# A change to a kernel

A Trainium2 kernel in Tile. Each change is traced through the code before it is run; then its result is given, and at the end why.

## The kernel

This version passes the check below. Parts that the changes do not touch are left out, as marked.

~~~python
from contextlib import ExitStack
import concourse.bass as bass
import concourse.tile as tile
from concourse import mybir
from concourse.masks import make_identity
from concourse._compat import with_exitstack
F32 = mybir.dt.float32
FR = mybir.dt.float32r
F16 = mybir.dt.float16
BF16 = mybir.dt.bfloat16
I32 = mybir.dt.int32
AF = mybir.ActivationFunctionType
OP = mybir.AluOpType
AX = mybir.AxisListType
P = 128
EPS = 1e-5
MAGIC = 1.5 * 2.0**23
# ... lines 18 to 23 stand in the diff
    tc: tile.TileContext,
    x: bass.AP,
    src: bass.AP,
    dst: bass.AP,
    edge_weight: bass.AP,
    wencT: bass.AP,
    benc: bass.AP,
    wdecT: bass.AP,
    bdec: bass.AP,
    conv: bass.AP,
    linT: bass.AP,
# ... lines 35 to 37 left out
):
    nc = tc.nc
    N, D = x.shape
    E = src.shape[0]
    EMB = conv.shape[0]
    T = 125
    NT = N // T
    KD = D // P
    EC = EMB // T
    CH = 2 * T
    NCH = N // CH
    HALF = D // 2
    GS = 5
    NG = N // GS
    NB = NG // T
    GRAN = 8
    WIN = P
    NW = (E - WIN) // GRAN + 1
# ... lines 56 to 62 stand in the diff
    dram = ctx.enter_context(tc.tile_pool(name="dram", bufs=1, space=bass.MemoryType.DRAM))
    ps_acc = ctx.enter_context(tc.tile_pool(name="ps_acc", bufs=4, space=bass.MemoryType.PSUM))
    ps_t = ctx.enter_context(tc.tile_pool(name="ps_t", bufs=2, space=bass.MemoryType.PSUM))
    ps_oh = ctx.enter_context(tc.tile_pool(name="ps_oh", bufs=2, space=bass.MemoryType.PSUM))
    class Slots:
        def __init__(self, tag, n):
            self.tag = tag
            self.free = list(range(n))
            self.of = {}
        def tile(self, shape, dtype, name):
            i = self.free.pop(0)
            t = mem.tile(shape, dtype, tag=f"{self.tag}{i}", name=name)
            self.of[name] = i
            return t
        def give(self, *names):
            for name in names:
                self.free.append(self.of.pop(name))
    big = Slots("big", N_BIG)
    mid = Slots("mid", N_MID)
    win = dram.tile([NW, 3, WIN], F32, name="win")
    x1_d = dram.tile([NT, P, D], F32, name="x1_d")
    c_d = dram.tile([NT, P, N], BF16, name="c_d")
# ... lines 85 to 89 left out
        if m < n:
            nc.sync.dma_start(dst_[m:], src_[m:])
    wenc = []
    wenc_v = wencT.rearrange("(k p) e -> p k e", p=P)
    xs = {}
    def rows(a, t):
        return a[: min(P, N - t * T)]
# ... lines 97 to 102 stand in the diff
    for j, f in enumerate(wencf):
        nc.sync.dma_start(f, wenc_v[:, 2 * j : 2 * j + 2, :])
# ... lines 105 to 118 stand in the diff
    nc.scalar.activation(table, half_neg[:, 0:1], AF.Sigmoid)
    idle = const.tile([P, 512], BF16, name="idle")
    nc.vector.memset(idle, 0.0)
    warm = ps_oh.tile([P, 512], F32, tag="poh", name="warm")
    for _ in range(WARM):
        nc.tensor.matmul(warm, idle[:, :P], idle, start=True, stop=True)
    ident = const.tile([P, P], F32, name="ident")
    make_identity(nc, ident)
    ident_b = const.tile([P, P], BF16, name="ident_b")
    nc.vector.tensor_copy(ident_b, ident)
    ones_b = const.tile([P, 1], BF16, name="ones_b")
    nc.vector.memset(ones_b, 1.0)
    ones_f = const.tile([P, 1], F32, name="ones_f")
    nc.vector.memset(ones_f, 1.0)
    ints = mid.tile([P, 512], I32, "ints")
    nc.gpsimd.iota(ints[:, :NG], pattern=[[GS, NG]], base=0, channel_multiplier=0)
    thr = const.tile([P, NG], F16, name="thr")
    nc.vector.tensor_copy(thr, ints[:, :NG])
    nc.gpsimd.iota(ints[:, NG : NG + P], pattern=[[1, P]], base=0, channel_multiplier=0)
    cols = const.tile([P, P], BF16, name="cols")
    nc.vector.tensor_copy(cols, ints[:, NG : NG + P])
    nc.gpsimd.iota(
        ints[:T, NG + P : NG + P + NB], pattern=[[GS * T, NB]], base=0, channel_multiplier=GS
    )
    base_f = const.tile([T, NB], F32, name="base_f")
    nc.vector.tensor_copy(base_f, ints[:T, NG + P : NG + P + NB])
    mid.give("ints")
    def stats(xt, mv):
# ... lines 147 to 150 left out
    def root(mv, rs):
        ve = small.tile([T, 1], F32, name="ve")
        nc.vector.tensor_scalar_add(ve, mv[:, 1:2], EPS)
        nc.gpsimd.tensor_tensor(rs[:, 0:1], ve, half_neg[:T, 0:1], op=OP.pow)
    def shift(mv, rs):
        nc.vector.scalar_tensor_tensor(
            rs[:, 1:2], mv[:, 0:1], -1.0, rs[:, 0:1], op0=OP.mult, op1=OP.mult
        )
    def relu(to, xt, rs):
        nc.scalar.activation(to, xt, AF.Relu, bias=rs[:, 1:2], scale=rs[:, 0:1])
    def half_transposed(t, q, pool=ps_t, tag="pt"):
        hi, lo = hn[t // 2]
        at = slice(t % 2 * T, (t % 2 + 1) * T)
        p = pool.tile([P, 512], F32, tag=tag, name="pt")[:, : 4 * T].rearrange("p (k n) -> p k n", k=4)
        for k in range(4):
            kk = 4 * q + k
            nc.tensor.transpose(p[:, k, :], xs[t][:T, kk * P : (kk + 1) * P], ident[:T, :T])
        ks = slice(4 * q, 4 * q + 4)
        nc.scalar.copy(hi[:, ks, at], p)
        nc.vector.tensor_sub(lo[:, ks, at], p, hi[:, ks, at])
    hn = {}
    def begin_chunk(c):
        hn[c] = tuple(big.tile([P, KD, CH], FR, f"hn{s}{c}") for s in "hl")
    norms = {}
    def row_stats(t):
        norms[t] = tuple(small.tile([T, 2], F32, name=n) for n in ("mv", "rs"))
        stats(xs[t], norms[t][0])
        root(*norms[t])
    def normed(t):
        shift(*norms[t])
        relu(xs[t][:T], xs[t][:T], norms[t][1])
# ... lines 182 to 223 stand in the diff
                smp[:, h * nj : (h + 1) * nj].unsqueeze(2).to_broadcast([T, nj, NG // 2, 2]),
# ... lines 225 to 234 stand in the diff
        ps = ps_t.tile([P, 512], F32, tag="pt", name="pstart")
        for b in range(NB):
            for j in range(half):
                nc.tensor.matmul(
                    ps[:T, b : b + 1], c[:, j, b * T : (b + 1) * T], ones_b[:T],
                    start=(j == 0), stop=(j == half - 1),
                )
        big.give("cmp0", "cmp1")
        sf = const.tile([T, NB], F32, name="sf")
        row = const.tile([T, NB], I32, name="row")
        nc.vector.tensor_scalar(sf, ps[:T, :NB], -1.0, 0.0, op0=OP.add, op1=OP.max)
        nc.vector.tensor_scalar(row, sf, float(NW - 1), None, op0=OP.min)
        edges["row"] = row
    def edge_gather():
        row = edges["row"]
        ed = big.tile([T, NB, 3, WIN], F32, "ed")
        for b in range(NB):
            nc.gpsimd.indirect_dma_start(
                out=ed[:, b].rearrange("p f e -> p (f e)"), out_offset=None,
                in_=win.rearrange("r f e -> r (f e)"),
                in_offset=bass.IndirectOffsetOnAxis(ap=row[:, b : b + 1], axis=0),
            )
# ... lines 257 to 289 stand in the diff
        eb = const.tile([P, NG, 2], BF16, name="eb")
        ed4 = mid.tile([P, NG * 8], BF16, "ed4")
        ek = ed4[:, : NG * 2].rearrange("p (g z) -> p g z", z=2)
        ew = ed4[:, NG * 2 :].rearrange("p (g q z) -> p g q z", q=3, z=2)
        for b in range(NB):
            p = ps_t.tile([P, 5, T + 1], BF16, tag="pt", name=f"pe{b}")
            for f in range(5):
                nc.tensor.transpose(p[:, f, :T], f5[:, b, f, :], ident_b[:T, :T])
            gs = slice(b * T, (b + 1) * T)
            nc.vector.tensor_copy(eb[:, gs], p[:, 0, :T].unsqueeze(2).to_broadcast([P, T, 2]))
            nc.vector.tensor_copy(ek[:, gs], p[:, 1, :T].unsqueeze(2).to_broadcast([P, T, 2]))
            for q in range(3):
                nc.vector.tensor_copy(
                    ew[:, gs, q], p[:, 2 + q, :T].unsqueeze(2).to_broadcast([P, T, 2])
                )
        edges.update(eb=eb, ek=ek, ew=ew)
        mid.give("f5")
    def edge_count():
        hp = ps_t.tile([P, 4, T], F32, tag="pt", name="hp")
        nc.tensor.matmul(hp[:1, 0, 0:1], edges["hits"], ones_f[:T], start=True, stop=True)
        hit_i = const.tile([1, 1], I32, name="hit_i")
        nc.vector.tensor_copy(hit_i, hp[:1, 0, 0:1])
        edges["hit"] = hit_i
    A = {}
    C = {}
    degp = const.tile([T, NT, NT], F32, name="degp")
    M = GS * NT
    STEPS = CH // (PB * GS)
    built = []
    def one_hots(n):
        gs = slice(n * PB, (n + 1) * PB)
        eb, ek, ew = edges["eb"], edges["ek"], edges["ew"]
        t = mid.tile([P, PB * (P + 4 * M)], BF16, f"oh{n}")
        bo = t[:, : PB * P].rearrange("p (g b) -> p g b", g=PB)
        mv = t[:, PB * P :].rearrange("p (g q m) -> p g q m", g=PB, q=4)
        nc.vector.tensor_tensor(
            pairs(bo), pairs(cols).unsqueeze(1).to_broadcast([P, PB, P // 2, 2]),
            eb[:, gs].unsqueeze(2).to_broadcast([P, PB, P // 2, 2]), op=OP.is_equal,
        )
        nc.vector.tensor_tensor(
            pairs(mv[:, :, 0, :]), pairs(cols[:, :M]).unsqueeze(1).to_broadcast([P, PB, M // 2, 2]),
            ek[:, gs].unsqueeze(2).to_broadcast([P, PB, M // 2, 2]), op=OP.is_equal,
        )
        nc.vector.tensor_tensor(
            pairs(mv[:, :, 1:4, :]),
            pairs(mv[:, :, 0, :]).unsqueeze(2).to_broadcast([P, PB, 3, M // 2, 2]),
            ew[:, gs].unsqueeze(3).to_broadcast([P, PB, 3, M // 2, 2]), op=OP.mult,
        )
        built.append((n, bo, mv))
    def adjacency():
        n, bo, mv = built.pop(0)
        c, i = divmod(n, STEPS)
        if i == 0:
            A[c] = [big.tile([T, 2, m, CH], FR, f"A{c}_{q}") for q, (_, m) in enumerate(APARTS)]
        p = ps_oh.tile([P, 512], F32, tag="poh", name="poh")[:, : PB * 2 * M].rearrange(
            "p (g m) -> p g m", g=PB
        )
        for g in range(PB):
            left = bo[:, g, :]
            nc.tensor.matmul(
                p[:, g, :], left, mv[:, g, 0:2, :].rearrange("p q m -> p (q m)"),
                start=True, stop=False,
            )
            nc.tensor.matmul(p[:, g, M:], left, mv[:, g, 2, :], start=False, stop=False)
            nc.tensor.matmul(p[:, g, M:], left, mv[:, g, 3, :], start=False, stop=True)
        mid.give(f"oh{n}")
        v = p.rearrange("p g (w a d) -> p w a g d", w=2, d=GS)
        at = slice(i * PB * GS, (i + 1) * PB * GS)
        parts = [
            [v[:T, 1, a0 : a0 + m]]
            + [t[:, s, :, at].rearrange("p a (g d) -> p a g d", d=GS) for s in range(2)]
            for (a0, m), t in zip(APARTS, A[c])
        ]
        for whole, hi, lo in parts:
            nc.scalar.copy(hi, whole)
        per = T // (PB * GS)
        j, k = divmod(n, per)
        if k == 0:
            C[j] = mid.tile([P, NT, T], BF16, f"cnt{j}")
        nc.scalar.copy(
# ... lines 370 to 372 left out
        for whole, hi, lo in parts:
            nc.vector.tensor_sub(lo, whole, hi)
        if k == per - 1:
            nc.vector.tensor_add(C[j][:T, j, :], C[j][:T, j, :], ident_b[:T, :T])
            nc.vector.tensor_reduce(degp[:, :, j], C[j][:T], AX.X, OP.add)
            move(c_d[:, :, j * T : (j + 1) * T].rearrange("a p d -> p a d"), C[j])
            mid.give(f"cnt{j}")
    todo = list(range(NG // PB))
    owed = [0.0]
    def edge_work(n):
        owed[0] += n
        while owed[0] >= 1 - 1e-6 and (todo or built):
# ... lines 385 to 391 stand in the diff
        hf = mid.tile([T, CH], F32, f"hf{c}_{ec}")
        nc.scalar.activation(
            hf, p[:T, :CH], AF.Sigmoid, bias=benc_sb[:, ec : ec + 1], scale=1.0
        )
        nc.scalar.copy(hT[c][:, 0, ec, :], hf)
        nc.vector.tensor_sub(hT[c][:, 1, ec, :], hf, hT[c][:, 0, ec, :])
        mid.give(f"hf{c}_{ec}")
    def encode(c, between):
        hi, lo = hn[c]
        hT[c] = big.tile([T, 2, EC, CH], FR, f"hT{c}")
        def left(k, ec, s):
# ... lines 403 to 427 stand in the diff
        f = mid.tile([P, 1024], F32, f"{name}f")
        size = 1
        for w in view.shape[1:]:
            size *= w
        fv = f[:n, :size]
        if len(view.shape) == 3:
            fv = fv.rearrange("p (a b) -> p a b", a=view.shape[1])
        move(fv, view)
        if extra is not None:
            nc.sync.dma_start(f[n : n + 1, :size], extra.rearrange("(a b) -> a b", a=1))
            n += 1
        staged[name] = (f[:n, :size], n, size)
    def split(name, low):
        f, n, size = staged.pop(name)
        w = big.tile([n, 2, size], FR, name)
        nc.scalar.copy(w[:, 0], f)
        low.tensor_sub(w[:, 1], f, w[:, 0])
        mid.give(f"{name}f")
        return w
    def load_square(ap, name):
        v = ap.rearrange("(k p) e -> p k e", p=T)
        for j in range(2):
            load(T, v[:, 2 * j : 2 * j + 2, :], f"{name}{j}")
    def split_square(name):
        ws = [split(f"{name}{j}", nc.gpsimd) for j in range(2)]
        return lambda k, s: ws[k // 2][:, s, (k % 2) * EMB : (k % 2 + 1) * EMB]
    hl = {}
    h2 = {}
    def linear(c, lin, between):
        hl[c] = mid.tile([T, EC, CH], F32, f"hl{c}")
        for ec in range(EC):
            es = slice(ec * T, (ec + 1) * T)
            p = ps_acc.tile([P, 512], F32, tag="acc", name="plin")
            product(
                p[:T, :CH],
                [
                    ([lin(k, s)[:, es] for s in range(2)], [hT[c][:, s, k, :] for s in range(2)])
                    for k in range(EC)
                ],
            )
            nc.scalar.copy(hl[c][:, ec, :], p[:T, :CH])
            between()
    def convolve(c, cv, between):
        h2[c] = big.tile([T, 2, 2, EMB], FR, f"h2_{c}")
        for i in range(2):
            p = ps_acc.tile([P, 512], F32, tag="acc", name="pconv")
            ns = slice(i * T, (i + 1) * T)
            product(
                p[:T, :EMB],
                [
                    ([hT[c][:, s, k, ns] for s in range(2)], [cv(k, s) for s in range(2)])
# ... lines 479 to 481 left out
            nc.scalar.copy(h2[c][:, 0, i, :], p[:T, :EMB])
            nc.vector.tensor_sub(h2[c][:, 1, i, :], p[:T, :EMB], h2[c][:, 0, i, :])
            between()
        big.give(f"hT{c}")
    aggT = {}
    def aggregate(c, between):
        agg = aggT[c] = big.tile([T + 1, 2, EC, CH], FR, f"agg{c}")
        nc.gpsimd.memset(agg[96:, 0, 0, :].bitcast(F32), 1.0)
        nc.gpsimd.memset(agg[96:, 1, 0, :].bitcast(F32), 0.0)
        for ec in range(EC):
            es = slice(ec * T, (ec + 1) * T)
            p = ps_acc.tile([P, 512], F32, tag="acc", name="pagg")
            terms = []
            for (a0, n), t in zip(APARTS, A[c]):
                for a in range(n):
                    s_ = a0 + a
                    terms.append(
                        (
                            [h2[s_ // 2][:, s, s_ % 2, es] for s in range(2)],
# ... lines 501 to 507 stand in the diff
            nc.vector.tensor_sub(agg[:T, 1, ec], h, agg[:T, 0, ec])
# ... lines 509 to 588 stand in the diff
    for c in range(NCH):
        convolve(c, cv, lambda: edge_work(1))
    big.give("conv0", "conv1")
# ... lines 592 to 598 stand in the diff
        elif c == 2:
            load(T, wdec_v[:, 2, :], "wdec2")
            load(T, wdec_v[:, 3, :], "wdec3")
            load_x(0)
        elif c == 3:
            wdec.extend(split(f"wdec{k}", nc.gpsimd) for k in range(EC))
            load_x(1)
    big.give(*(f"h2_{c}" for c in range(NCH)))
    mid.give("ed4")
    dinv = const.tile([T, NT], F32, name="dinv")
    deg = const.tile([T, NT], F32, name="deg")
    nc.vector.tensor_reduce(deg, degp, AX.X, OP.add)
    nc.gpsimd.tensor_tensor(dinv, deg, half_neg[:T], op=OP.pow)
    nc.sync.dma_start(dinv_d.rearrange("(t p) -> p t", p=T), dinv)
    CPARTS = ((0, 4), (4, 4), (8, 2))
    ct, cr = {}, {}
    sc = const.tile([T, NT], F32, name="sc")
    def load_counts(c):
        for t in (2 * c, 2 * c + 1):
            cr[t] = mid.tile([P, N], BF16, f"cr{t}")
            move(cr[t], c_d[t])
    def begin_counts(c):
        ct[c] = [mid.tile([T, m, CH], FR, f"ct{c}_{q}") for q, (_, m) in enumerate(CPARTS)]
    def counts(c, n):
        i, q = divmod(n, 3)
        t = 2 * c + i
        k0, m = CPARTS[q]
        p = ps_t.tile([P, 4, 2 * T], BF16, tag="pt", name="pct")
        for k in range(m):
            nc.tensor.transpose(
                p[:T, k, :T], cr[t][:T, (k0 + k) * T : (k0 + k + 1) * T], ident_b[:T, :T]
            )
        nc.scalar.copy(ct[c][q][:, :, i * T : (i + 1) * T], p[:T, :m, :T])
    def bias_factor(t):
        sp = small.tile([T, 2], F32, name="sp")
        for q in range(2):
            junk = mid.tile([T, N // 2], F32, f"junk{t}_{q}")
            nc.vector.scalar_tensor_tensor(
                junk, cr[t][:T, q * (N // 2) : (q + 1) * (N // 2)], 1.0, dinv_b[q],
                op0=OP.mult, op1=OP.mult, accum_out=sp[:, q : q + 1],
            )
            mid.give(f"junk{t}_{q}")
        mid.give(f"cr{t}")
        nc.vector.tensor_add(sc[:, t : t + 1], sp[:, 0:1], sp[:, 1:2])
        nc.vector.tensor_scalar(
            sc[:, t : t + 1], sc[:, t : t + 1], dinv[:, t : t + 1], None, op0=OP.mult
        )
    rs2 = const.tile([T, NT, 2], F32, name="rs2")
    y, yf, w1 = {}, {}, []
    w1_v = w1T.rearrange("(k p) e -> p k e", p=P)
    b1_sb = mid.tile([T, D], F32, "b1")
    dinv_b = [mid.tile([T, N // 2], F32, f"dinv_b{q}") for q in range(2)]
    def low_of_y(t):
        nc.vector.tensor_sub(y[t][:, 1], yf[t], y[t][:, 0])
        mid.give(f"yf{t}")
    for t in range(NT):
# ... lines 655 to 657 left out
        for half in range(2):
            cs = slice(half * HALF, (half + 1) * HALF)
            p = ps_acc.tile([P, 512], F32, tag="acc", name="pdec")
            terms = []
            for k in range(EC):
                r = T + (k == 0)
                terms.append(
                    (
                        [aggT[c][:r, s, k, ns] for s in range(2)],
                        [wdec[k][:r, s, cs] for s in range(2)],
                    )
# ... lines 669 to 674 stand in the diff
        rs = rs2[:, t, :]
# ... lines 676 to 685 stand in the diff
        nc.scalar.copy(y[t][:, 0], yf[t])
        mid.give(f"x{t}")
        if i == 1:
            big.give(f"agg{c}")
        if t == 2:
            nc.sync.dma_start(b1_sb, b1.partition_broadcast(T))
            for q in range(2):
                nc.sync.dma_start(
                    dinv_b[q],
                    dinv_d[q * (N // 2) : (q + 1) * (N // 2)].partition_broadcast(T),
                )
# ... lines 697 to 737 stand in the diff
        for t in (2 * c, 2 * c + 1):
            r = mid.tile([P, D], F32, f"res{t}")
            move(rows(r, t), rows(x1_d[t], t))
            x1[t] = r[:T]
            nc.vector.scalar_tensor_tensor(
                x1[t], b1_sb, sc[:, t : t + 1], x1[t], op0=OP.mult, op1=OP.add
            )
        units = [(2 * c + i, half) for i in range(2) for half in range(2)]
        ps = {u: ps_acc.tile([P, 512], F32, tag="acc", name="pout") for u in units}
        def multiply(u, m):
            t, half = u
            for n, (i, j) in enumerate(PARTS):
                nc.tensor.matmul(
                    ps[u][:T, :], z[c][m // 2][:, i, m % 2, (t % 2) * T : (t % 2 + 1) * T],
                    w1[m][:, j, half * HALF : (half + 1) * HALF],
                    start=(m == 0 and n == 0), stop=(m == KD - 1 and n == 2),
                )
        more = c + 1 < NCH
        if more:
            begin_counts(c + 1)
        for m in range(KD // 2):
            for u in units:
                multiply(u, m)
            if more:
                counts(c + 1, m)
        for n, u in enumerate(units):
            t, half = u
            for m in range(KD // 2, KD):
                multiply(u, m)
            if more and n < 2:
                counts(c + 1, 4 + n)
            cs = slice(half * HALF, (half + 1) * HALF)
            nc.vector.scalar_tensor_tensor(
                x1[t][:, cs], ps[u][:T, :], dinv[:, t : t + 1], x1[t][:, cs],
                op0=OP.mult, op1=OP.add,
            )
            move(out[t * T : (t + 1) * T, cs], x1[t][:, cs])
        mid.give(*(f"res{2 * c + i}" for i in range(2)), *(f"z{c}_{q}" for q in range(KD // 2)))
    for c in range(NCH):
# ... lines 777 to 782 stand in the diff
            bias_factor(2 * c + 3)
    return nc.values_load(edges["hit"], min_val=0, max_val=E)
TABLES = 2
BLK = 8
EARLIER = 1024.0
@with_exitstack
def tile_any_edges(
    ctx: ExitStack,
# ... lines 791 to 793 left out
    dst: bass.AP,
# ... lines 795 to 799 left out
    conv: bass.AP,
    linT: bass.AP,
# ... lines 802 to 804 left out
):
    nc = tc.nc
    N, D = x.shape
    E = src.shape[0]
    EMB = conv.shape[0]
    NN = N * N
    NT = -(-N // P)
    KD = D // P
    EC = 4
# ... lines 814 to 816 left out
    node_tiles = [(t * P, min(P, N - t * P)) for t in range(NT)]
    node_chunks = [(t, node_tiles[t : t + 4]) for t in range(0, NT, 4)]
    const = ctx.enter_context(tc.tile_pool(name="const", bufs=1))
    small = ctx.enter_context(tc.tile_pool(name="small", bufs=3))
    dram = ctx.enter_context(tc.tile_pool(name="dram", bufs=1, space=bass.MemoryType.DRAM))
    ps_acc = ctx.enter_context(tc.tile_pool(name="ps_acc", bufs=4, space=bass.MemoryType.PSUM))
    ps_t = ctx.enter_context(tc.tile_pool(name="ps_t", bufs=2, space=bass.MemoryType.PSUM))
    ps_mm = ctx.enter_context(tc.tile_pool(name="ps_mm", bufs=2, space=bass.MemoryType.PSUM))
    tables = [dram.tile([NN + P, 2], F32, name=f"table{r}") for r in range(TABLES)]
    key_d = dram.tile([NC, P], F32, name="key_d")
    ident = const.tile([P, P], F32, name="ident")
    make_identity(nc, ident)
    eps = const.tile([P, 1], F32, name="eps")
    nc.vector.memset(eps, EPS)
    x1 = [const.tile([P, D], F32, name=f"x1_{t}") for t in range(NT)]
    hh = const.tile([P, EC * N + NT * EMB], F32, tag="hh", name="hh")
    hlT = hh[:EP, : EC * N].rearrange("p (c n) -> p c n", c=EC)
    h2 = hh[:, EC * N :].rearrange("p (t e) -> p t e", t=NT)
    wts = const.tile([P, KD * EMB + 2 * EC * EMB], F32, tag="wts", name="wts")
    wenc_sb = wts[:, : KD * EMB].rearrange("p (k e) -> p k e", k=KD)
    conv_sb = wts[:EP, KD * EMB : KD * EMB + EC * EMB].rearrange("p (k e) -> p k e", k=EC)
    lin_sb = wts[:EP, KD * EMB + EC * EMB :].rearrange("p (k e) -> p k e", k=EC)
    wdec_sb = const.tile([EP, EC, D], F32, name="wdec_sb")
    benc_sb = const.tile([EP, EC], F32, name="benc_sb")
    bias_d = const.tile([P, D], F32, tag="bias", name="bias_d")
    def layernorm_stats(t, pt, mv):
        st = small.tile([P, 2, 6], F32, name="st")
        for i in range(2):
            nc.vector.bn_stats(st[:pt, i, :], x1[t][:pt, i * HALF : (i + 1) * HALF])
        nc.vector.bn_aggr(mv, st[:pt])
    def layernorm_scale(n, m, mv, rs):
        nc.scalar.activation(rs[:n, :m, 0], mv[:n, :m, 1], AF.Sqrt, bias=eps[:n], scale=1.0)
        nc.vector.reciprocal(rs[:n, :m, 0], rs[:n, :m, 0])
        nc.vector.scalar_tensor_tensor(
            rs[:n, :m, 1], mv[:n, :m, 0], -1.0, rs[:n, :m, 0], op0=OP.mult, op1=OP.mult
        )
    with tc.tile_pool(name="first", bufs=2) as work, tc.tile_pool(name="edges", bufs=1) as ep:
        zeros = ep.tile([P, N], F32, name="zeros")
        nc.gpsimd.memset(zeros, 0.0)
        ndiff = ep.tile([P, P], I32, name="ndiff")
        nc.gpsimd.iota(ndiff, pattern=[[1, P]], base=0, channel_multiplier=-1)
        spare_i = ep.tile([P, 1], I32, name="spare_i")
        nc.gpsimd.iota(spare_i, pattern=[[0, 1]], base=NN, channel_multiplier=1)
        for r in range(TABLES):
            rows = tables[r][:NN, :].rearrange("(s d) c -> s (d c)", s=N)
            for t, (n0, pt) in enumerate(node_tiles):
                for i in range(2):
                    nc.scalar.dma_start(rows[n0 : n0 + pt, i * N : (i + 1) * N], zeros[:pt, :])
# ... lines 865 to 867 left out
        for c0 in range(0, NC, P):
# ... lines 869 to 871 left out
            for what, arr in (("s", src), ("d", dst)):
                e = work.tile([P, P], I32, tag=f"edge_{what}", name=f"edge_{what}{c0}")
# ... lines 874 to 881 left out
                ids.append(e)
            key = work.tile([P, P], F32, name=f"key{c0}", tag="key")
            nc.vector.scalar_tensor_tensor(
                key[:n], ids[0][:n], float(N), ids[1][:n], op0=OP.mult, op1=OP.add
            )
            nc.sync.dma_start(key_d[c0 : c0 + n, :], key[:n])
            pk = ps_t.tile([P, 4, P], F32, tag="pt", name=f"pk{c0}")
# ... lines 889 to 942 left out
        for t, (n0, pt) in enumerate(node_tiles):
# ... lines 944 to 951 left out
        def edges(n):
# ... lines 953 to 961 left out
        for t, (n0, pt) in enumerate(node_tiles):
# ... lines 963 to 967 left out
        for c0, tiles in [(t, node_tiles[t : t + 2]) for t in range(0, NT, 2)]:
# ... lines 969 to 971 left out
            for i, (n0, pt) in enumerate(tiles):
                t = c0 + i
                hn = work.tile([P, D], F32, tag="hn", name=f"hn{t}")
# ... lines 975 to 979 left out
                    p = ps_t.tile([P, 4, P], F32, tag="pt", name=f"pt{t}_{g}")
# ... lines 981 to 989 left out
                p = ps_acc.tile([P, 512], F32, tag="acc", name=f"ph{c0}_{ec}")
# ... lines 991 to 1008 left out
                p = ps_acc.tile([P, 512], F32, tag="acc", name=f"pl{c0}_{ec}")
# ... lines 1010 to 1021 left out
    second = ctx.enter_context(tc.tile_pool(name="second", bufs=1))
# ... lines 1023 to 1028 left out
    for n, (t0, tiles) in enumerate(node_chunks):
        m0 = tiles[0][0]
        nodes = sum(pt for _, pt in tiles)
        acc = [ps_acc.tile([P, 512], F32, tag="acc", name=f"pa{n}_{ec}") for ec in range(EC)]
        for s, (s0, sp) in enumerate(node_tiles):
            parts = []
# ... lines 1035 to 1048 left out
            p = ps_t.tile([P, 4, P], F32, tag="pt", name=f"pc{n}_{s}")
# ... lines 1050 to 1059 left out
        for ec in range(EC):
# ... lines 1061 to 1063 left out
        for i, (n0, pt) in enumerate(tiles):
# ... lines 1065 to 1082 left out
    for t, (n0, pt) in enumerate(node_tiles):
        nc.vector.tensor_add(cT[:pt, t, n0 : n0 + pt], cT[:pt, t, n0 : n0 + pt], ident[:pt, :pt])
    g = const.tile([P, NT, D], F32, tag="hh", name="g")
    for t, (n0, pt) in enumerate(node_tiles):
        hn = second.tile([P, D], F32, tag="raw", bufs=4, name=f"hn2_{t}")
# ... lines 1088 to 1092 left out
            p = ps_t.tile([P, 4, P], F32, tag="pt", name=f"pt2_{t}_{q}")
# ... lines 1094 to 1099 left out
        for half in range(2):
# ... lines 1101 to 1109 left out
    for t, (n0, pt) in enumerate(node_tiles):
        o = second.tile([P, D], F32, tag="raw", bufs=4, name=f"o{t}")
        for half in range(2):
            cols = slice(half * HALF, (half + 1) * HALF)
            p = ps_acc.tile([P, 512], F32, tag="acc", name=f"po{t}_{half}")
# ... lines 1115 to 1124 left out
def kernel(x, src, dst, edge_weight, L0_gnn_wenc, L0_gnn_benc, L0_gnn_wdec, L0_gnn_bdec,
# ... lines 1126 to 1137 left out
    arrays, args = {}, []
    for name, a in ins.items():
        a = _np.ascontiguousarray(a)
        arrays[f"in_{name}_dram"] = a
        args.append(nc.dram_tensor(f"in_{name}_dram", a.shape, mybir.dt.from_np(a.dtype), kind="ExternalInput").ap())
    args.append(nc.dram_tensor("out_0_dram", tuple(x.shape), F32, kind="ExternalOutput").ap())
# ... lines 1144 to 1149 left out
~~~

## The check

Each version is built for the chip and then run in the instruction-level simulator with its race detector on. The run must end, and the outputs must be finite and agree with the reference within bounds. A version can fail by a data race, a semaphore race, a deadlock, NaN or inf, wrong values, a read of memory that it has not written, or a refusal by the build. The simulator fills memory that was never written with NaN and refuses most reads of bytes that still belong to an earlier tile. Tile gives a tile its slot at its first write; tiles of one tag take their slots in the order in which the code first writes them, while other ready work may be reordered; a deadlock over slots is found when the kernel is built.

## Change 1, to the kernel above

~~~diff
--- before.py
+++ after.py
@@ -18,6 +18,39 @@
 N_BIG = 18
 N_MID = 14
 WARM = 22
+ORDER = {
+    (0, -1): "stats 0, norm 0, stats 1, high 0, norm 1, low 0, half 0 0, half 0 1, half 1 0, half 1 1, high 1, low 1, high 2, lowp 2, stats 2, high 3, low 3",
+    (0, 0): "norm 2, stats 3",
+    (0, 2): "norm 3, stats 4",
+    (0, 4): "half 2 0, half 2 1, norm 4, stats 5",
+    (0, 5): "half 3 0",
+    (0, 6): "half 3 1, norm 5",
+    (1, 0): "stats 6, half 4 0",
+    (1, 1): "half 4 1",
+    (1, 2): "norm 6, stats 7",
+    (1, 3): "half 5 0",
+    (1, 4): "norm 7, starts 0",
+    (1, 5): "half 5 1, load 8, load 9",
+    (1, 6): "starts 1",
+    (2, 0): "stats 8, half 6 0",
+    (2, 1): "half 6 1",
+    (2, 2): "norm 8, stats 9",
+    (2, 3): "half 7 0",
+    (2, 4): "norm 9, starts 2",
+    (2, 5): "half 7 1",
+    (2, 6): "rows, gather",
+    (3, 0): "half 8 0",
+    (3, 1): "half 8 1, lin",
+    (3, 2): "fields",
+    (3, 3): "half 9 0",
+    (3, 5): "half 9 1",
+    (3, 6): "keys",
+    (4, 0): "columns",
+    (4, 1): "count, conv",
+    (4, 3): "splitlin, work",
+    (4, 5): "work",
+    (4, 7): "work",
+}
 @with_exitstack
 def kernel_body(
     ctx: ExitStack,
@@ -56,7 +89,6 @@
     NS = E // GRAN
     PB = 5
     APARTS = ((0, 4), (4, 4), (8, 2))
-    ctx.enter_context(tc.manual_schedule())
     const = ctx.enter_context(tc.tile_pool(name="const", bufs=1))
     mem = ctx.enter_context(tc.tile_pool(name="mem", bufs=1))
     small = ctx.enter_context(tc.tile_pool(name="small", bufs=4))
@@ -97,6 +129,8 @@
     def load_x(t):
         xs[t] = mid.tile([P, D], F32, f"x{t}")
         move(rows(xs[t], t), rows(x[t * T :, :], t))
+    in_order = ExitStack()
+    in_order.enter_context(tc.manual_schedule())
     load_x(0)
     load_x(1)
     wencf = [mid.tile([P, 2, EMB], F32, f"wencf{j}") for j in range(KD // 2)]
@@ -105,14 +139,14 @@
     benc_sb = const.tile([T, EC], F32, name="benc_sb")
     nc.sync.dma_start(benc_sb, benc)
     dsb = const.tile([T, NS // T, GRAN], I32, name="dsb")
-    nc.sync.dma_start(dsb, dst.rearrange("(p j g) -> p j g", p=T, g=GRAN))
-    for t in range(2, 6):
+    for t in range(2, 8):
         load_x(t)
     for i, a in enumerate((src, dst, edge_weight)):
         v = bass.AP(a.tensor, a.offset, [[GRAN, NW], [1, WIN]])
         if a.dtype != F32:
             v = v.bitcast(F32)
         move(win[:, i, :], v)
+    nc.sync.dma_start(dsb, dst.rearrange("(p j g) -> p j g", p=T, g=GRAN))
     half_neg = const.tile([P, NT], F32, name="half_neg")
     nc.vector.memset(half_neg, -0.5)
     table = const.tile([P, 1], F32, name="table")
@@ -182,42 +216,31 @@
     wenc.extend(big.tile([P, 2, 2, EMB], FR, f"wenc{j}") for j in range(KD // 2))
     def high_wenc(j):
         nc.scalar.copy(wenc[j][:, 0], wencf[j])
-    def low_wenc(j):
-        nc.vector.tensor_sub(wenc[j][:, 1], wencf[j], wenc[j][:, 0])
+    def low_wenc(j, low=nc.vector):
+        low.tensor_sub(wenc[j][:, 1], wencf[j], wenc[j][:, 0])
         mid.give(f"wencf{j}")
-    begin_chunk(0)
-    row_stats(0)
-    normed(0)
-    row_stats(1)
-    high_wenc(0)
-    normed(1)
-    low_wenc(0)
-    half_transposed(0, 0)
-    half_transposed(0, 1)
-    half_transposed(1, 0, ps_oh, "poh")
-    half_transposed(1, 1, ps_oh, "poh")
-    mid.give("x0", "x1")
-    for j in range(1, KD // 2):
-        high_wenc(j)
-        low_wenc(j)
     def pairs(ap):
         names = "abcdef"[: len(ap.shape) - 1]
         return ap.rearrange(f"{' '.join(names)} (y z) -> {' '.join(names)} y z", z=2)
     PARTS = ((0, 0), (0, 1), (1, 0))
-    def product(p, terms):
+    def product(p, terms, between=None):
         for part, (i, j) in enumerate(PARTS):
             for n, (left, right) in enumerate(terms):
                 nc.tensor.matmul(
                     p, left[i], right[j],
                     start=(part == 0 and n == 0), stop=(part == 2 and n == len(terms) - 1),
                 )
+            if part == 1 and between:
+                between()
     edges = {}
-    def edge_starts():
-        smp = const.tile([T, NS // T, 2], F16, name="smp")
-        nc.vector.tensor_copy(smp, dsb[:, :, 0:1].to_broadcast([T, NS // T, 2]))
+    def edge_starts(h):
         nj = NS // T // 2
-        both = []
-        for h in range(2):
+        both = edges.setdefault("both", [])
+        if h == 0:
+            edges["smp"] = const.tile([T, NS // T, 2], F16, name="smp")
+            nc.vector.tensor_copy(edges["smp"], dsb[:, :, 0:1].to_broadcast([T, NS // T, 2]))
+        smp = edges["smp"]
+        if h < 2:
             c = big.tile([T, nj, NG], BF16, f"cmp{h}")
             nc.vector.tensor_tensor(
                 pairs(c), pairs(thr[:T]).unsqueeze(1).to_broadcast([T, nj, NG // 2, 2]),
@@ -225,10 +248,11 @@
                 op=OP.is_gt,
             )
             both.append(c)
-        c, half = both[0], nj // 2
-        nc.vector.tensor_add(c, c, both[1])
-        nc.vector.tensor_add(c[:, :half], c[:, :half], c[:, half:])
-        edges["below"] = c
+        else:
+            c, half = both[0], nj // 2
+            nc.vector.tensor_add(c, c, both[1])
+            nc.vector.tensor_add(c[:, :half], c[:, :half], c[:, half:])
+            edges["below"] = c
     def edge_rows():
         c = edges["below"]
         half = c.shape[1] // 2
@@ -257,33 +281,36 @@
         edges["ed"] = ed
     def edge_fields():
         ed = edges["ed"]
-        wk = big.tile([T, 7, NB, WIN], F32, "wk")
+        wk = edges["wk"] = big.tile([T, 7, NB, WIN], F32, "wk")
         sf, df, dd, m, a, key, r = (wk[:, i] for i in range(7))
-        f5 = mid.tile([T, NB, 5, WIN], BF16, "f5")
-        nc.vector.tensor_copy(sf, ed[:, :, 0, :].bitcast(I32))
-        nc.vector.tensor_copy(df, ed[:, :, 1, :].bitcast(I32))
-        nc.vector.tensor_tensor(
+        f5 = edges["f5"] = mid.tile([T, NB, 5, WIN], BF16, "f5")
+        hit = edges["hits"] = const.tile([T, 1], F32, name="hit")
+        w = ed[:, :, 2, :]
+        pool, vec = nc.gpsimd, nc.vector
+        pool.tensor_copy(sf, ed[:, :, 0, :].bitcast(I32))
+        pool.tensor_scalar(a, sf, 1.0 / T, -0.496, op0=OP.mult, op1=OP.add)
+        pool.tensor_scalar(a, a, MAGIC, None, op0=OP.add)
+        pool.tensor_scalar(a, a, -MAGIC, None, op0=OP.add)
+        vec.tensor_copy(df, ed[:, :, 1, :].bitcast(I32))
+        vec.tensor_tensor(
             dd, df, base_f.unsqueeze(2).to_broadcast([T, NB, WIN]), op=OP.subtract
         )
-        nc.vector.tensor_scalar(m, dd, 0.0, None, op0=OP.is_ge)
-        hit = edges["hits"] = const.tile([T, 1], F32, name="hit")
-        nc.vector.scalar_tensor_tensor(
+        vec.tensor_scalar(m, dd, 0.0, None, op0=OP.is_ge)
+        vec.scalar_tensor_tensor(
             m.rearrange("p b e -> p (b e)"), dd.rearrange("p b e -> p (b e)"), float(GS),
             m.rearrange("p b e -> p (b e)"), op0=OP.is_lt, op1=OP.mult, accum_out=hit,
         )
-        nc.vector.tensor_scalar(a, sf, 1.0 / T, -0.496, op0=OP.mult, op1=OP.add)
-        nc.vector.tensor_scalar(a, a, MAGIC, None, op0=OP.add)
-        nc.vector.tensor_scalar(a, a, -MAGIC, None, op0=OP.add)
+        vec.tensor_copy(f5[:, :, 2, :], w)
+        pool.tensor_sub(r, w, f5[:, :, 2, :])
+        pool.tensor_copy(f5[:, :, 3, :], r)
+        pool.tensor_sub(f5[:, :, 4, :], r, f5[:, :, 3, :])
+    def edge_keys():
+        wk, f5 = edges["wk"], edges["f5"]
+        sf, df, dd, m, a, key, r = (wk[:, i] for i in range(7))
         nc.vector.scalar_tensor_tensor(f5[:, :, 0, :], a, -float(T), sf, op0=OP.mult, op1=OP.add)
         nc.vector.scalar_tensor_tensor(key, a, float(GS), dd, op0=OP.mult, op1=OP.add)
         nc.vector.scalar_tensor_tensor(key, key, 1.0, m, op0=OP.add, op1=OP.mult)
         nc.vector.tensor_scalar(f5[:, :, 1, :], key, -1.0, None, op0=OP.add)
-        w = ed[:, :, 2, :]
-        nc.vector.tensor_copy(f5[:, :, 2, :], w)
-        nc.vector.tensor_sub(r, w, f5[:, :, 2, :])
-        nc.vector.tensor_copy(f5[:, :, 3, :], r)
-        nc.vector.tensor_sub(f5[:, :, 4, :], r, f5[:, :, 3, :])
-        edges["f5"] = f5
         big.give("ed", "wk")
     def edge_columns():
         f5 = edges["f5"]
@@ -385,7 +412,7 @@
             owed[0] -= 1
             if todo:
                 one_hots(todo.pop(0))
-            while len(built) > (2 if todo else 0):
+            if len(built) > 2 or not todo:
                 adjacency()
     hT = {}
     def encoded(c, ec, p):
@@ -403,25 +430,31 @@
             return wenc[k // 2][:, s, k % 2, ec * T : (ec + 1) * T]
         if c == 0:
             ps = [ps_acc.tile([P, 512], F32, tag="acc", name="penc") for _ in range(EC)]
-            for k in range(KD):
+            def multiply(ec, k):
+                for n, (i, j) in enumerate(PARTS):
+                    nc.tensor.matmul(
+                        ps[ec][:T, :CH], left(k, ec, i), hn[c][j][:, k, :],
+                        start=(k == 0 and n == 0), stop=(k == KD - 1 and n == 2),
+                    )
+            for k in range(KD // 2):
                 for ec in range(EC):
-                    for n, (i, j) in enumerate(PARTS):
-                        nc.tensor.matmul(
-                            ps[ec][:T, :CH], left(k, ec, i), (hi, lo)[j][:, k, :],
-                            start=(k == 0 and n == 0), stop=(k == KD - 1 and n == 2),
-                        )
+                    multiply(ec, k)
                 between(k)
             for ec in range(EC):
+                for k in range(KD // 2, KD):
+                    multiply(ec, k)
                 encoded(c, ec, ps[ec])
+                between(KD // 2 + ec)
         else:
             for ec in range(EC):
                 p = ps_acc.tile([P, 512], F32, tag="acc", name="penc")
                 product(
                     p[:T, :CH],
                     [([left(k, ec, s) for s in range(2)], (hi[:, k, :], lo[:, k, :])) for k in range(KD)],
+                    lambda: between(2 * ec),
                 )
                 encoded(c, ec, p)
-                between(ec)
+                between(2 * ec + 1)
         big.give(f"hnh{c}", f"hnl{c}")
     staged = {}
     def load(n, view, name, extra=None):
@@ -501,7 +534,7 @@
                             [t[:, s, a, :] for s in range(2)],
                         )
                     )
-            product(p[:T, :CH], terms)
+            product(p[:T, :CH], terms, between)
             h = hl[c][:, ec, :]
             nc.vector.tensor_add(h, h, p[:T, :CH])
             nc.scalar.copy(agg[:T, 0, ec], h)
@@ -509,80 +542,40 @@
             between()
         big.give(*(f"A{c}_{i}" for i in range(len(APARTS))))
         mid.give(f"hl{c}")
-    begin_chunk(1)
-    cv = lin = None
+    parts = {}
+    halves = []
+    def half(t, q):
+        half_transposed(t, q, *((ps_oh, "poh") if t == 1 else (ps_t, "pt")))
+        halves.append(t)
+        if halves.count(t) == 2:
+            mid.give(f"x{t}")
+    def split_lin():
+        parts["lin"] = split_square("lin")
+    what = {
+        "stats": row_stats, "norm": normed, "half": half, "load": load_x,
+        "high": high_wenc, "low": low_wenc, "lowp": lambda j: low_wenc(j, nc.gpsimd),
+        "starts": edge_starts, "rows": edge_rows, "gather": edge_gather, "fields": edge_fields,
+        "keys": edge_keys, "columns": edge_columns, "count": edge_count,
+        "lin": lambda: load_square(linT, "lin"), "conv": lambda: load_square(conv, "conv"),
+        "splitlin": split_lin, "work": lambda: edge_work(1),
+    }
+    def between(slot):
+        for step in ORDER.get(slot, "").split(", "):
+            if step:
+                name, *args = step.split()
+                what[name](*map(int, args))
+    begin_chunk(0)
+    between((0, -1))
     for c in range(NCH):
-        def between_first(k):
-            if k == 0:
-                row_stats(2)
-            elif k == 2:
-                normed(2)
-                row_stats(3)
-            elif k == 3:
-                half_transposed(2, 0)
-            elif k == 4:
-                half_transposed(2, 1)
-                normed(3)
-            elif k == 5:
-                half_transposed(3, 0)
-            elif k == 6:
-                half_transposed(3, 1)
-                mid.give("x2", "x3")
-                row_stats(4)
-            elif k == 7:
-                normed(4)
-                row_stats(5)
-        def between(ec):
-            t = 2 * c + 2
-            if t < NT:
-                if ec == 0:
-                    begin_chunk(c + 1)
-                    half_transposed(t, 0)
-                    half_transposed(t, 1)
-                    normed(t + 1)
-                elif ec == 1:
-                    half_transposed(t + 1, 0)
-                elif ec == 2:
-                    half_transposed(t + 1, 1)
-                    mid.give(f"x{t}", f"x{t + 1}")
-                    if t + 2 < NT:
-                        row_stats(t + 2)
-                elif t + 2 < NT:
-                    normed(t + 2)
-                    row_stats(t + 3)
-            if c == 1:
-                if ec == 0:
-                    load_x(6)
-                    load_x(7)
-                elif ec == 1:
-                    edge_starts()
-                    load_x(8)
-                    load_x(9)
-                elif ec == 2:
-                    edge_rows()
-                    edge_gather()
-            elif c == 2:
-                if ec == 1:
-                    edge_fields()
-                elif ec == 3:
-                    edge_columns()
-                    load_square(linT, "lin")
-            elif c > 2:
-                if (c, ec) == (4, 0):
-                    edge_count()
-                    load_square(conv, "conv")
-                if (c, ec) == (4, 1):
-                    parts["lin"] = split_square("lin")
-                edge_work(10 / 8)
-        parts = {}
-        if c == 0:
-            encode(c, between_first)
-        else:
-            encode(c, between)
+        if c + 1 < NCH:
+            begin_chunk(c + 1)
+        encode(c, lambda n: between((c, n)))
+    in_order.close()
+    cv = None
     lin = parts["lin"]
     big.give(*(f"wenc{j}" for j in range(KD // 2)))
     for c in range(NCH):
-        linear(c, lin, lambda: edge_work(0.5))
+        linear(c, lin, lambda: edge_work(0.7))
         if c == 1:
             cv = split_square("conv")
     big.give("lin0", "lin1")
@@ -592,7 +585,7 @@
     wdec_v = wdecT.rearrange("(k p) e -> p k e", p=T)
     wdec = []
     for c in range(NCH):
-        aggregate(c, lambda: edge_work(20 / 16))
+        aggregate(c, lambda: edge_work(0.8))
         if c == 1:
             load(T, wdec_v[:, 0, :], "wdec0", bdec)
             load(T, wdec_v[:, 1, :], "wdec1")
@@ -669,6 +662,8 @@
                 )
             product(p[:T, :], terms)
             nc.vector.tensor_add(xt[:, cs], xt[:, cs], p[:T, :])
+            if 5 <= t < 8:
+                counts(0, 2 * (t - 5) + half)
         if t + 2 < NT:
             load_x(t + 2)
         mv = small.tile([T, 2], F32, name="mv")
@@ -676,10 +671,12 @@
         stats(xt, mv)
         root(mv, rs)
         move(rows(x1_d[t], t), rows(xs[t], t))
-        if t > 0:
+        if 0 < t < NT - 1:
             low_of_y(t - 1)
         shift(mv, rs)
         nc.vector.tensor_scalar(rs, rs, dinv[:, t : t + 1], None, op0=OP.mult)
+        if t == NT - 1:
+            low_of_y(t - 1)
         yf[t] = mid.tile([T, D], F32, f"yf{t}")
         y[t] = big.tile([T, 2, D], FR, f"y{t}")
         relu(yf[t], xt, rs)
@@ -697,41 +694,48 @@
         elif t == 3:
             load_counts(0)
             begin_counts(0)
-        elif 5 <= t < 8:
-            counts(0, 2 * (t - 5))
-            counts(0, 2 * (t - 5) + 1)
-        if t == 7:
-            bias_factor(0)
-        elif t == 8:
-            bias_factor(1)
+        if 4 <= t < 7:
+            load(P, w1_v[:, t - 4, :], f"w1_{t - 4}")
+        if 6 <= t < 9:
+            w1.append(split(f"w1_{t - 6}", nc.gpsimd))
     low_of_y(NT - 1)
     big.give(*(f"wdec{k}" for k in range(EC)))
-    for k in range(KD):
+    for k in range(len(w1), KD):
         load(P, w1_v[:, k, :], f"w1_{k}")
-        w1.append(split(f"w1_{k}", nc.gpsimd))
+        w1.append(split(f"w1_{k}", nc.vector if k < 5 else nc.gpsimd))
     z = {}
     def gathered(c):
         z[c] = [mid.tile([P, 2, 2, CH], FR, f"z{c}_{q}") for q in range(KD // 2)]
-        groups = [list(range(6)), [6], [7]] if c == 0 else [[m] for m in range(KD)]
-        for ms in groups:
-            ps = [
-                (ps_acc if i < 4 else ps_oh).tile(
-                    [P, 512], F32, tag="acc" if i < 4 else "poh", name="pz"
-                )
-                for i in range(len(ms))
-            ]
-            for k in range(NT):
-                for m, p in zip(ms, ps):
+        ps = {}
+        def multiply(ms, ks):
+            for k in ks:
+                for m in ms:
                     for s in range(2):
                         nc.tensor.matmul(
-                            p[:, :CH], y[k][:, s, m * P : (m + 1) * P], ct[c][k // 4][:, k % 4, :],
+                            ps[m][:, :CH], y[k][:, s, m * P : (m + 1) * P],
+                            ct[c][k // 4][:, k % 4, :],
                             start=(k == 0 and s == 0), stop=(k == NT - 1 and s == 1),
                         )
-            for m, p in zip(ms, ps):
-                nc.scalar.copy(z[c][m // 2][:, 0, m % 2, :], p[:, :CH])
-                nc.vector.tensor_sub(
-                    z[c][m // 2][:, 1, m % 2, :], p[:, :CH], z[c][m // 2][:, 0, m % 2, :]
-                )
+        def begin(m, pool=ps_acc, tag="acc"):
+            ps[m] = pool.tile([P, 512], F32, tag=tag, name="pz")
+        def end(m):
+            p, zt = ps.pop(m), z[c][m // 2]
+            nc.scalar.copy(zt[:, 0, m % 2, :], p[:, :CH])
+            nc.vector.tensor_sub(zt[:, 1, m % 2, :], p[:, :CH], zt[:, 0, m % 2, :])
+        first = 6 if c == 0 else 0
+        if first:
+            for m in range(first):
+                begin(m, *((ps_oh, "poh") if m < 2 else (ps_acc, "acc")))
+            multiply(range(4), range(4))
+            multiply(range(4, first), range(4))
+            multiply(range(first), range(4, NT - 2))
+            for m in range(first):
+                multiply([m], range(NT - 2, NT))
+                end(m)
+        for m in range(first, KD):
+            begin(m)
+            multiply([m], range(NT))
+            end(m)
         mid.give(*(f"ct{c}_{q}" for q in range(len(CPARTS))))
     def finish(c):
         x1 = {}
@@ -777,6 +781,9 @@
         if c + 1 < NCH:
             load_counts(c + 1)
         gathered(c)
+        if c == 0:
+            bias_factor(0)
+            bias_factor(1)
         finish(c)
         if c + 1 < NCH:
             bias_factor(2 * c + 2)
~~~

### Trace

**Step 1. The hunks, in order.**
- `ORDER` table added.
- `manual_schedule` now covers only the stretch from `load_x(0)` to `in_order.close()`.
- `load_x` runs 2..7 up front; the `dsb` DMA moves after the `win` DMAs.
- `low_wenc` may run on gpsimd; `product` gets a mid-group callback.
- `edge_starts` is cut in three; `edge_keys` is split off `edge_fields`, with some ops moved to gpsimd.
- `edge_work` drains at most one adjacency per unit.
- `encode(0)` becomes k-halved; `encode`/`aggregate` get mid-product callbacks.
- The first phase is driven by the table; rates become 0.7 and 0.8.
- In decode, `counts` moves into the half loop, `w1` loads come early, and `low_of_y` moves for t=9.
- `gathered` is reordered; `bias_factor(0/1)` moves after `gathered(0)`.

**Step 2. Shapes.** `HALF` fills a 512-wide bank, so D=1024 and KD=8. With T=125, EC=4 and NT=10 (CPARTS covers 10), N=1250, NCH=5, CH=250, NG=250, NB=2. PB·GS=25, STEPS=10, and 50 one-hot units exist. `Slots.tile` does `self.free.pop(0)`, so an empty list would break the build: 14 mid, 18 big.

**Step 3. Mid slots at the start.** x0, x1, four wencf and x2..x7 make 12; `ints` makes 13, then 12. In slot (0,-1) the steps free wencf0, x0, x1, wencf1, wencf2 and wencf3, leaving 6. This fits.

**Step 4. Is every half preceded by its norm and its chunk?** norm 0 and 1 precede half 0 and 1. norm 2 (0,0) and norm 3 (0,2) precede (0,4) and (0,5). norm 4 (0,4) precedes (1,0); norm 5 (0,6) precedes (1,3). norm 6 and 7 (1,2),(1,4) precede (2,0),(2,3); norm 8 and 9 (2,2),(2,4) precede (3,0),(3,3). `begin_chunk(c + 1)` runs before `encode(c)`. At most two `mv`/`rs` are pending, against bufs=4. All four wenc pairs are written before encode 0. x8 and x9 are loaded at (1,5) and read at (2,0),(2,2).

**Step 5. Encode callbacks.** For c=0 the indices are 0..3, then 4+ec = 4..7; for the others 2·ec and 2·ec+1. Every key in `ORDER` is hit. For each `ps[ec]`, k runs 0..3, then 4..7, with start at k=0 and stop at k=7: one group, one bank, four `ps_acc` banks.

**Step 6. Does a callback inside an open group disturb it?** `first_mm` clears bits over one bank's zero region, as the Trainium skill's PSUM page states. The callbacks write `ps_t` or `ps_oh` tiles, never the open `acc` tile's bank. The group's partial sum stands.

**Step 7. Edge pieces.** `smp` and cmp0 are written at (1,4), cmp1 at (1,6), the sum at (2,4), rows and gather at (2,6), fields at (3,2), keys at (3,6), columns at (4,0). `edge_keys` recreates the same `wk[:, i]` views: sf and a were written by gpsimd, df, dd and m by vector, f5 columns 2, 3, 4 in fields. All five f5 columns exist before the transposes. The gpsimd operands (`ed`, `wk`, `f5`, `wencf`, `wenc`) are in SBUF, so the PSUM prohibition is not met. The ops act per partition, and the MAGIC add and subtract remain separate instructions with fp32 outputs. The cross-engine edges are Tile's.

**Step 8. Big slots in encode.** wenc 4 + hn0, hn1 4 + hT0 = 9. c=1 peaks at 12 with cmp0 and cmp1, c=2 at 13. c=3 has wenc 4, hn3 and hn4 4, hT 4, ed, wk = 14. c=4 has wenc 4, hn4 2, hT 5, lin 2, A0 3 = 16. It fits.

**Step 9. Is the adjacency complete before each aggregate?** Units before aggregation: 3 + 20·0.7 + 10 = 27. The `len(built) > 2` rule gives 25 adjacencies. Each aggregate adds 8·0.8 = 6.4. Before c=2 there are 39 units, 37 adjacencies (30 needed). Before c=3: 46 and 44 (40 needed). Before c=4: 27+25.6 = 52.6, so 52 units. Unit 50 empties `todo` and leaves two built; units 51 and 52 drain them, giving 50 of 50. Exactly enough, so `A[4]` and `degp` are whole.

**Step 10. Big slots in aggregation.** At its start: h2 5 + A0..A2 9 = 14, agg0 = 15. By the end of aggregate 0, 33 units give 31 adjacencies, so A3 is allocated before A0 is given: 18 of 18. The last pop finds a slot. Later peaks are 17. In mid: hl 2, ed4, oh 3, cnt 1, wdec 4, x0 = 12.

**Step 11. Mid slots in decode.** Fixed: b1 and dinv_b, 3. With cr 2 and ct 3 from t=3, t=5 peaks at 13. t=6 starts with 3+5+x6,x7+yf5+w1_0,w1_1 = 13; `load_x(8)` makes 14; low_of_y gives 13, yf6 14, x6 given 13, w1_2 14, then the split frees one. t=7 again reaches 14. t=9 stays at 10.

**Step 12. Big slots in decode.** At t=9: wdec 4, y 10, w1 3, agg4 1 = 18 exactly. After the gives, y 10 + w1 8 = 18 exactly. `range(len(w1), KD)` continues at 3, so w1's order holds.

**Step 13. Gather phase.** Mid: 3 + cr0..3 4 + ct 3 + z 4 = 14 exactly. ct's release and the bias factors leave 9; `finish(0)` adds res 2 and ct 3, 14 again. sc[0] and sc[1] are written before `finish(0)` reads them, and cr0/cr1 are still held until then. `counts(0, 2 * (t - 5) + half)` covers 0..5. In `gathered(0)` each m gets k 0..3, 4..7, 8..9 once; two `ps_oh` and four `ps_acc` banks are used.

**Step 14. Does automatic order break `adjacency`'s shared bank?** Each g's start clears the bank's bits, so a later g's start between an earlier g's matmuls would lose a sum. The first matmul reads `mv[:, g, 0:2, :]`, whose q=1 is written by the same multiply as q=2 and 3. All are therefore ready together, and TensorE completes matmuls in program order. How the scheduler breaks ties is not printed.

**Step 15. Names and space.** The function `half` is captured in `what` before the decode loop rebinds the name. The widest slot stays 8192 bytes in big and 4096 in mid, and no new const tile appears.

**Step 16. Weighing.** Slot pools reach exactly 14 and 18 several times but never exceed them. The riskiest new reliance is `aggregate(4)` on A[4], closed by 52 units at `edge_work(0.8)` called twice per ec. What remains is the switch out of `manual_schedule` midway. The forecast is a pass.

Verdict before the run: it passes the check (chance of passing: 77 in 100).

### Result

The version passed the check.

## Why change 1 passed

A near version read memory that it had not written, or went out of bounds:

~~~text
RuntimeError: Attempt to read data for sbuf tensor A4_0_3117 (id: 211) accessed memory that's potentially conflicting with
  - A0_2_1137 (line 106, id: 136)
~~~

From that version to this one:

~~~diff
--- before.py
+++ after.py
@@ -576,5 +576,5 @@
     big.give(*(f"wenc{j}" for j in range(KD // 2)))
     for c in range(NCH):
-        linear(c, lin, lambda: edge_work(0.65))
+        linear(c, lin, lambda: edge_work(0.7))
         if c == 1:
             cv = split_square("conv")
@@ -586,5 +586,5 @@
     wdec = []
     for c in range(NCH):
-        aggregate(c, lambda: edge_work(0.75))
+        aggregate(c, lambda: edge_work(0.8))
         if c == 1:
             load(T, wdec_v[:, 0, :], "wdec0", bdec)
~~~

The tightest place is `aggregate(4)`. It reads every column of `A[4]`, so all 50 adjacencies must already be written in program order. `edge_work` builds one one-hot per unit and keeps two queued (`if len(built) > 2 or not todo:`), so 52 units are needed.

This version has 3 from the `work` entries, 20 × 0.7 = 14 from `linear` and 10 from `convolve`. Four aggregates add 4 × 8 × 0.8 = 25.6, for 52.6 in all. Unit 50 leaves two built, and units 51 and 52 drain them.

The near version used 0.65 and 0.75: 3 + 13 + 10 + 24 = 50 units and 48 adjacencies. The first pass of `aggregate(4)` then read the last 50 columns of `A[4]` before adjacencies 48 and 49 had been issued. Those bytes still belonged to an earlier tile of the reused slot, and the message names the pair: `A4_0` read, `A0_2` conflicting. The lines `edge_work(0.7)` and `edge_work(0.8)` prevent this.

The deciding rule comes from the code's counts and the message: a read must follow, in program order, the write of its bytes. Tile orders a read after writes already traced and cannot supply a later one.

The trace in hindsight. The forecast was right. Step 9 decided it: 52 units, 50 adjacencies, "Exactly enough". Recounted, its 25, 37 and 44 adjacencies before c=0, 2 and 3 hold, as do the slot peaks of 18 and 14 in steps 10 to 13. The pass settles for the simulator two open doubts: the midway end of `manual_schedule`, and the tie-breaking left open in step 14. Step 2 inferred its sizes from the code, since the input shapes are not printed. Step 14's readiness argument did not rest on a printed scheduler rule. Chip behaviour: not run.

To carry over. When producer work is spread over callbacks at fractional rates, sum the units issued before each consumer, subtract the queue's lag, and compare with what that consumer reads, the last consumer above all.
